# A change to a kernel

A Trainium2 kernel in raw Bass. Each change is traced through the code before it is run; then its result is given, and at the end why.

## The inputs

From the reference program:

~~~python
kernel_name = 'mk_flamingo_gated_d1_seqx_r4_ab3ac4'
~~~

The reference program's inputs, by name, type and shape:

~~~text
x: float32 [4, 512, 512]
ctx_2048: float32 [4, 512, 512]
g_xattn: float32 [1]
g_ffn: float32 [1]
L0_ffn_Wg: float32 [512, 8]
L0_ffn_w1: float32 [8, 512, 2048]
L0_ffn_w2: float32 [8, 2048, 512]
~~~

## The kernel

This version passes the check below. Parts that the changes do not touch are left out, as marked.

~~~python
from contextlib import ExitStack
import concourse.bass as bass
from concourse import mybir
F32 = mybir.dt.float32
F16 = mybir.dt.float16
I32 = mybir.dt.int32
ALU = mybir.AluOpType
ACT = mybir.ActivationFunctionType
X = mybir.AxisListType.X
P = 128
B, T, D = 4, 512, 512
E, F = 8, 2048
S = B * T
C = 640
MT = T // P
NT = S // P
KD = D // P
NF = F // P
NS = C // P
WIDE = 512
FULL = WIDE // P
REST = C - WIDE
EPS = 1e-5
FP8_MAX = 448.0
ACT_EPS, W_EPS = 1e-4, 1e-6
EXPONENT = 0x7F800000
TOP_MANTISSA = 0x00400000
SNAP = 2.0 ** 20
SNAP_MIN = 1.5 * 2.0 ** 14
W_TOP = 32.0
W_LEAST = 2.0 ** -100
GATE_SCALE = 2.0 ** 14
SKIP = 4096.0
def need(eng, sem, value):
    if not isinstance(value, int) or value > 0:
        eng.wait_ge(sem, value)
def alone(eng, sem):
    eng.sem_inc(sem, 1)
class Chain:
    def __init__(self, eng, sem, base, steps):
        self.eng, self.sem, self.base, self.steps, self.n = eng, sem, base, steps, 0
    def step(self, ins):
        ins.then_inc(self.sem, 1)
        self.n += 1
        self.eng.wait_ge(self.sem, self.base + self.n)
    def end(self):
        assert self.n == self.steps, (self.n, self.steps)
def build(nc, x, ctx_in, g_xattn, g_ffn, wg, w1, w2, out, xsplit):
    with ExitStack() as stack:
        def sb(name, shape, dt):
            return stack.enter_context(nc.sbuf_tensor(name, shape, dt))
        def ps(name, shape, dt):
            return stack.enter_context(nc.psum_tensor(name, shape, dt))
        def sem(name):
            return stack.enter_context(nc.semaphore(name))
# ... lines 56 to 65 left out
        w1_split = sb("w1_split", [P, 2, KD, F], F16)
        KB = 256
        region = sb("region", [P, 102 * KB], F32)
        def cut(start_kib, kib, dt=F32):
            piece = region[:, start_kib * KB:(start_kib + kib) * KB]
            return piece if dt == F32 else piece.bitcast(dt)
        w2_split = cut(0, 32, F16).rearrange("p (h f d) -> p h f d", h=2, f=NF)
        hidden = cut(32, 40, F16).rearrange("p (h f c) -> p h f c", h=2, f=NF)
        xT = cut(72, 10, F16).rearrange("p (j c) -> p j c", j=2 * KD)
        x_slots = cut(82, 10, F16).rearrange("p (s c) -> p s c", s=NS)
        acc = cut(92, 10).rearrange("p (s d) -> p s d", s=NS)
# ... lines 77 to 89 left out
        ident16 = sb("ident16", [P, P], F16)
        before = sb("before", [P, P], F16)
        ones16 = sb("ones16", [P, P], F16)
# ... lines 93 to 120 left out
        loads = sb("loads", [P, E], I32)
# ... lines 122 to 128 left out
        empty = sb("empty", [P, NS], F32)
        row_next = sb("row_next", [P, NS], I32)
        back_next = sb("back_next", [P, NS], I32)
        back_now = sb("back_now", [P, NS], I32)
        gate_next = sb("gate_next", [P, NS], F32)
        gate_now = sb("gate_now", [P, NS], F32)
        top1 = sb("top1", [P, NF], F32)
        top2 = sb("top2", [P, KD], F32)
        peak = sb("peak", [P, 2], F32)
        peak_all = sb("peak_all", [P, 2], F32)
        unit = sb("unit", [P, 2], F32)
        w_scale = sb("w_scale", [P, 2], F32)
        w_unscale = sb("w_unscale", [P, 2], F32)
        above = cut(32, 4).rearrange("p (i e f) -> p i e f", i=NT, e=E)
        equal = cut(36, 4).rearrange("p (i e f) -> p i e f", i=NT, e=E)
        mm1 = [ps(f"mm1_{i}", [P, 2, 512], F32) for i in range(2)]
        mm2 = [ps(f"mm2_{i}", [P, D], F32) for i in range(2)]
        marks_ps = ps("marks_ps", [P, 512], F32)
        xT_ps = ps("xT_ps", [P, 2 * KD, P], F16)
        def products(f):
            return mm1[f % 2][:, :, :].rearrange("p c h -> p (c h)")[:, 0:C]
        turn = [mm1[k // 2][:, k % 2, :] for k in range(KD)]
        prod = [mm2[0][:, :], mm2[1][:, :], xT_ps[:, :, :].rearrange("p j t -> p (j t)").bitcast(F32), marks_ps[:, :]]
        xT_banks = [xT_ps, mm2[0][:, :].bitcast(F16).rearrange("p (j t) -> p j t", j=2 * KD)]
        gates_ps = turn[0][0:E, :]
        logit_ps = turn[1][:, 0:MT * E].rearrange("p (m e) -> p m e", m=MT)
        within_ps = marks_ps[:, 0:NT * E].rearrange("p (i e) -> p i e", i=NT)
# ... lines 156 to 159 left out
        x_up_ready x_upped c_up_ready c_upped x_rounded ln1 var1 std1_ready centred ctop ctop_all xq_ready cq_ready xT_turned cT_turned xqT_ready
        cqT_ready prod_done prod_read ln2 var2 std2_ready norm_scale xn_ready xn_hi split_ready
        xnT_turned xnT_ready gates_done gates_kept logits_done logits_read route exp_in exp_out chosen_ready counts_done loads_ready
        pool_passed dve_passed pe_passed picked onehot_ready found_done found_read idx_ready
        peak1_in peak1_out peak2_in peak2_out scale1_ready scale2_ready scaling
        peaked now_ready w1_hi w1_lo w2_hi w2_lo mm1_done hidden_hi hidden_done mm2_done combined
        turned_slots xT_ready""".split()
        q = {n: sem(n) for n in names}
        w1_in = [q[f"w1_in{k}"] for k in range(KD)]
        w2_in = [q[f"w2_in{k}"] for k in range(KD)]
        x_got = [sem(f"x_got{s}") for s in range(NS)]
        acc_got = [sem(f"acc_got{s}") for s in range(NS)]
        rows_back = [sem(f"rows_back{s}") for s in range(NS)]
        LN1_STEPS, LN1_HEAD, LN2_STEPS = 19, 2, 7
        FIND_STEPS, SCALE_STEPS = 3, 3
        WF = NF // KD
        block = stack.enter_context(nc.Block())
        @block.sync
        def _(sp):
            sp.dma_start(x_all[:, 0:MT, :], x_t[:, 0:MT, :]).then_inc(q["x_first"], 16)
            sp.dma_start(cq.rearrange("p (m d) -> p m d", m=MT), ctx_t[0]).then_inc(q["ctx_landed"], 16)
            sp.dma_start(x_all[:, MT:NT, :], x_t[:, MT:NT, :]).then_inc(q["x_rest"], 16)
            def load_w1(e, after):
                for k in range(KD):
                    if after is not None:
                        sp.wait_ge(q["w1_lo"], after + k + 1)
                    sp.dma_start(w1_stage[:, k, :], w1_t[e, :, k, :]).then_inc(w1_in[k], 16)
            def load_w2(e, after):
                for k in range(KD):
                    if after is not None:
                        sp.wait_ge(q["w2_lo"], after + WF * (k + 1))
                    sp.dma_start(w2_stage[:, WF * k:WF * (k + 1), :],
                                 w2_t[e, :, WF * k:WF * (k + 1), :]).then_inc(w2_in[k], 16)
            def load_context(b):
                sp.wait_ge(q["cT_turned"], b * KD)
                sp.dma_start(cq.rearrange("p (m d) -> p m d", m=MT), ctx_t[b]).then_inc(q["ctx_landed"], 16)
            def store(b):
                sp.wait_ge(q["split_ready"], b + 1)
                sp.dma_start(out_t[b], x_all[:, bass.ds(b * MT, MT), :]).then_inc(q["rows_out"], 16)
                sp.dma_start(xsplit_t[b], xn_split.rearrange("p m h d -> p m (h d)")).then_inc(q["split_out"], 16)
                sp.wait_ge(q["split_out"], 16 * b + 16)
                sp.sem_inc(q["split_free"], 1)
            sp.sem_inc(q["split_free"], 1)
            load_context(1)
            load_w1(0, None)
            load_w2(0, None)
            with nc.sync.Fori(1, B - 1) as b:
                load_context(b + 1)
                store(b - 1)
            store(B - 2)
            store(B - 1)
            sp.wait_ge(x_got[NS - 1], 16)
            with nc.sync.Fori(0, E - 1) as e:
                load_w1(e + 1, e * KD)
                load_w2(e + 1, e * NF)
        @block.gpsimd
        def _(pool):
# ... lines 217 to 234 left out
            def context_peaks(b):
                pool.wait_ge(q["ctop"], b + 1)
                alone(pool, q["pool_passed"])
                nc.gpsimd.partition_all_reduce(c_all[:, :], c_top[:, :], P,
                                               bass.bass_isa.ReduceOp.max).then_inc(q["ctop_all"], 1)
            def low_rows(b):
                pool.wait_ge(q["xn_hi"], b + 1)
                alone(pool, q["pool_passed"])
                nc.gpsimd.tensor_tensor(xn_split[:, :, 1, :], xn[:, :, :], xn_split[:, :, 0, :],
                                        ALU.subtract).then_inc(q["split_ready"], 1)
            def context_up(b):
                pool.wait_ge(q["c_up_ready"], b + 1)
                alone(pool, q["pool_passed"])
                parts = cq.rearrange("p (j d) -> p j d", d=P)
                nc.gpsimd.tensor_tensor(parts, parts, c_up[:, :].unsqueeze(2).broadcast_to([P, MT * KD, P]),
                                        ALU.mult).then_inc(q["c_upped"], 1)
            for b in range(2):
                context_peaks(b)
# ... lines 253 to 257 left out
            def weight_peak(j, n):
                pool.wait_ge(q[f"peak{j + 1}_in"], n + 1)
                alone(pool, q["pool_passed"])
                nc.gpsimd.partition_all_reduce(peak_all[:, j:j + 1], peak[:, j:j + 1], P,
                                               bass.bass_isa.ReduceOp.max).then_inc(q[f"peak{j + 1}_out"], 1)
            def gather_x(n):
                pool.wait_ge(q["idx_ready"], n + 1)
                alone(pool, q["pool_passed"])
                for s in range(NS):
                    pool.indirect_dma_start(
                        x_slots[:, s, :], None, xsplit,
                        bass.IndirectOffsetOnAxis(ap=row_next[:, s:s + 1], axis=0)).then_inc(x_got[s], 16)
            def gather_acc():
                for s in range(NS):
                    pool.indirect_dma_start(
                        acc[:, s, :], None, out_rows,
                        bass.IndirectOffsetOnAxis(ap=row_next[:, s:s + 1], axis=0)).then_inc(acc_got[s], 16)
            def scatter(e, s):
                pool.wait_ge(q["combined"], e * NS + s + 2)
                alone(pool, q["pool_passed"])
                pool.indirect_dma_start(
                    out_rows, bass.IndirectOffsetOnAxis(ap=back_now[:, s:s + 1], axis=0), acc[:, s, :], None,
                    bounds_check=S - 1, oob_is_err=False).then_inc(rows_back[s], 16)
            low_rows(B - 2)
            weight_peak(0, 0)
            low_rows(B - 1)
            weight_peak(1, 0)
            pool.wait_ge(q["rows_out"], 16 * B)
            pool.wait_ge(q["split_out"], 16 * B)
            gather_x(0)
            gather_acc()
            with nc.gpsimd.Fori(0, E - 1) as e:
                weight_peak(0, e + 1)
                gather_x(e + 1)
                for s in range(KD - 1):
                    scatter(e, s)
                weight_peak(1, e + 1)
                for s in range(KD - 1, NS):
                    scatter(e, s)
                for s in range(NS):
                    pool.wait_ge(rows_back[s], 16 * e + 16)
                    alone(pool, q["pool_passed"])
                gather_acc()
            for s in range(NS):
                scatter(E - 1, s)
            for s in range(NS):
                pool.wait_ge(rows_back[s], 16 * E)
        @block.tensor
        def _(pe):
            def turn_inputs(b):
                pe.wait_ge(q["cq_ready"], b + 1)
                for k in range(KD):
                    for m in range(MT):
                        mm = pe.transpose(turn[k][:, m * P:(m + 1) * P], cq[:, (m * KD + k) * P:(m * KD + k + 1) * P],
                                          ident32[:, :])
                    mm.then_inc(q["cT_turned"], 1)
                pe.wait_ge(q["xq_ready"], b + 1)
                for k in range(KD):
                    pe.wait_ge(q["cqT_ready"], b * KD + k + 1)
                    for m in range(MT):
                        mm = pe.transpose(turn[k][:, m * P:(m + 1) * P], xq[:, (m * KD + k) * P:(m * KD + k + 1) * P],
                                          ident32[:, :])
                    mm.then_inc(q["xT_turned"], 1)
                pe.wait_ge(q["xqT_ready"], b * KD + KD)
            def attend(b):
                for m in range(MT):
                    need(pe, q["prod_read"], (b - 1) * MT + m + 1)
                    for k in range(KD):
                        mm = pe.matmul(prod[m], xqT[:, k, m * P:(m + 1) * P], cqT[:, k, :],
                                       start=(k == 0), stop=(k == KD - 1))
                    mm.then_inc(q["prod_done"], 1)
            def turn_logits(b):
                pe.wait_ge(q["gates_kept"], b + 1)
                alone(pe, q["pe_passed"])
                for m in range(MT):
                    mm = pe.transpose(logit_ps[:, m, :], gates[:, m * P:(m + 1) * P], ident32[0:E, 0:E])
                mm.then_inc(q["logits_done"], 1)
            def router(b, first=False):
                pe.wait_ge(q["xn_ready"], b + 1)
                for k in range(KD):
                    for m in range(MT):
                        mm = pe.transpose(turn[k][:, m * P:(m + 1) * P], xn[:, m, k * P:(k + 1) * P], ident32[:, :])
                    mm.then_inc(q["xnT_turned"], 1)
                pe.wait_ge(q["xnT_ready"], b * KD + KD)
                if not first:
                    turn_logits(b - 1)
                for k in range(KD):
                    mm = pe.matmul(gates_ps, wg_sb[:, k, :], xnT[:, k, :], start=(k == 0), stop=(k == KD - 1))
                mm.then_inc(q["gates_done"], 1)
            pe.wait_ge(q["consts"], 1)
            def logits_taken(b):
                pe.wait_ge(q["gates_kept"], b + 1)
                pe.wait_ge(q["logits_read"], b + 1)
# ... lines 351 to 367 left out
            pe.matmul(marks_ps[:, 0:NT * E], before[:, :], flat, start=True, stop=True)
            pe.matmul(mm1[0][:, 0, 0:NT * E], ones16[:, :], flat, start=True, stop=True).then_inc(q["counts_done"], 1)
            def find(n, i):
                if i == 0:
                    pe.wait_ge(q["found_read"], n + 1)
                pe.wait_ge(q["onehot_ready"], n * NT + i + 1)
                for s in range(NS):
                    mm = pe.matmul(found_ps[:, s, :], onehot[:, i % 2, s * P:(s + 1) * P], marks_now[:, i, :],
                                   start=(i == 0 and s == 0), stop=(i == NT - 1), skip_group_check=True)
                mm.then_inc(q["found_done"], 1)
            def turn_slots(n, s, into=xT_ps, free=None):
                pe.wait_ge(x_got[s], 16 * n + 16)
                need(pe, q["xT_ready"], n * NS + s if free is None else free)
                for j in range(2 * KD):
                    mm = pe.transpose(into[:, j, :], x_slots[:, s, j * P:(j + 1) * P], ident16[:, :])
                mm.then_inc(q["turned_slots"], 1)
            for i in range(NT):
                find(0, i)
            for s in range(NS):
                turn_slots(0, s, xT_banks[s % 2], s - 1)
            def expert(e, last, rest):
                pe.wait_ge(q["w1_lo"], e * KD + KD)
                pe.wait_ge(q["xT_ready"], e * NS + NS)
                blocks = [(0, WIDE)] + ([(WIDE, rest)] if rest else [])
                for f in range(NF):
                    pe.wait_ge(q["hidden_done"], e * NF + f + 1)
                    cols = slice(f * P, (f + 1) * P)
                    for k in range(KD):
                        for wh, xh in ((0, 0), (0, 1), (1, 0)):
                            for start, size in blocks:
                                mm = pe.matmul(products(f)[:, start:start + size], w1_split[:, wh, k, cols],
                                               xT[:, xh * KD + k, start:start + size],
                                               start=(k == 0 and wh + xh == 0), stop=(k == KD - 1 and wh == 1))
                    mm.then_inc(q["mm1_done"], 1)
                    if not last:
                        find(e + 1, f)
                for s in range(NS if rest else FULL):
                    if s != 1:
                        pe.wait_ge(q["combined"], e * NS + max(s, 1))
                    for f in range(NF):
                        if not last and f % (NF // 2) == 0 and 3 <= 2 * s + f // (NF // 2) < 3 + NS:
                            turn_slots(e + 1, 2 * s + f // (NF // 2) - 3)
                        if s == 0:
                            pe.wait_ge(q["w2_lo"], e * NF + f + 1)
                            pe.wait_ge(q["hidden_done"], e * NF + f + 3)
                        for hh, wh in ((0, 0), (0, 1), (1, 0)):
                            mm = pe.matmul(mm2[s % 2][:, :], hidden[:, hh, f, s * P:(s + 1) * P], w2_split[:, wh, f, :],
                                           start=(f == 0 and hh + wh == 0), stop=(f == NF - 1 and hh == 1))
                    mm.then_inc(q["mm2_done"], 1)
                if not rest:
                    pe.wait_ge(q["combined"], e * NS + FULL)
                    pe.matmul(mm2[FULL % 2][:, 0:E], ident16[:, :], ones16[:, 0:E], start=True,
                              stop=True).then_inc(q["mm2_done"], 1)
            def expert_by_load(e, last):
                load = pe.value_load(loads[0:1, bass.ds(e, 1)], min_val=0, max_val=S)
                with pe.If(load <= WIDE):
                    expert(e, last, 0)
                with pe.Else():
                    with pe.If(load <= WIDE + REST // 2):
                        expert(e, last, REST // 2)
                    with pe.Else():
                        expert(e, last, REST)
            pe.wait_ge(q["loads_ready"], 1)
            with nc.tensor.Fori(0, E - 1) as e:
                expert_by_load(e, False)
            expert_by_load(E - 1, True)
        @block.scalar
        def _(act):
            act.sem_inc(q["logits_read"], 1)
            def x_tile(b, m):
                return x_all[:, bass.ds(b * MT + m, 1), :].rearrange("p o d -> p (o d)")
            def split_w1(n, k):
                act.wait_ge(q["scale1_ready"], n + 1)
                nc.scalar.activation(w1_split[:, 0, k, :], w1_stage[:, k, :], ACT.Copy,
                                     scale=w_scale[:, 0:1]).then_inc(q["w1_hi"], 1)
            def copy_turned(b, turned, done, dst):
                for k in range(KD):
                    act.wait_ge(turned, b * KD + k + 1)
                    nc.scalar.activation(dst[:, k, :], turn[k], ACT.Copy).then_inc(done, 1)
            def centre(b):
                act.wait_ge(q["var1"], b + 1)
                nc.scalar.activation(std[:, :], var_eps[:, :], ACT.Sqrt).then_inc(q["std1_ready"], 1)
                for m in range(MT):
                    last = nc.scalar.activation(xq[:, m * D:(m + 1) * D], x_tile(b, m), ACT.Identity,
                                                bias=neg_mean[:, m:m + 1])
                last.then_inc(q["centred"], 1)
            def normalise(b):
                act.wait_ge(q["var2"], b + 1)
                nc.scalar.activation(std_b[:, :], var_eps2[:, :], ACT.Sqrt).then_inc(q["std2_ready"], 1)
                act.wait_ge(q["norm_scale"], b + 1)
                need(act, q["split_ready"], b)
                for m in range(MT):
                    last = nc.scalar.activation(xn[:, m, :], x_tile(b, m), ACT.Identity, bias=shift[:, m:m + 1],
                                                scale=rstd_b[:, m:m + 1])
                last.then_inc(q["xn_ready"], 1)
            def halve(b):
                act.wait_ge(q["split_free"], b + 1)
                act.wait_ge(q["xn_ready"], b + 1)
                nc.scalar.activation(xn_split[:, :, 0, :], xn[:, :, :], ACT.Copy).then_inc(q["xn_hi"], 1)
            def keep_gates(b):
                act.wait_ge(q["gates_done"], b + 1)
                nc.scalar.activation(gates, gates_ps, ACT.Copy).then_inc(q["gates_kept"], 1)
            def keep_logits(b):
                act.wait_ge(q["logits_done"], b + 1)
                nc.scalar.activation(logits[:, bass.ds(b * MT, MT), :], logit_ps, ACT.Copy).then_inc(q["logits_read"], 1)
            def up(b):
                act.wait_ge(q["x_up_ready"], b + 1)
                for j in range(MT * KD):
                    last = nc.scalar.activation(xq[:, j * P:(j + 1) * P], xq[:, j * P:(j + 1) * P], ACT.Copy,
                                                scale=x_up[:, j // KD, j % KD:j % KD + 1])
                last.then_inc(q["x_upped"], 1)
            def down(b):
                act.wait_ge(q["x_rounded"], b + 1)
                for j in range(MT * KD):
                    last = nc.scalar.activation(xq[:, j * P:(j + 1) * P], xq[:, j * P:(j + 1) * P], ACT.Copy,
                                                scale=x_deq[:, j // KD, j % KD:j % KD + 1])
                last.then_inc(q["xq_ready"], 1)
                copy_turned(b, q["xT_turned"], q["xqT_ready"], xqT)
            centre(0)
            up(0)
            act.wait_ge(q["consts_in"], 48)
            nc.scalar.activation(tanhs[:, :], gains[:, :], ACT.Tanh).then_inc(q["tanh_ready"], 1)
            down(0)
            centre(1)
            def keep(b):
                if b > 0:
                    keep_logits(b - 1)
                keep_gates(b)
# ... lines 496 to 514 left out
            split_w1(0, 1)
            act.wait_ge(q["exp_in"], 1)
            nc.scalar.activation(prob[:, :, :], prob[:, :, :], ACT.Exp).then_inc(q["exp_out"], 1)
            split_w1(0, 2)
            split_w1(0, 3)
            def copy_slots(n, s, bank=xT_ps):
                act.wait_ge(q["turned_slots"], n * NS + s + 1)
                nc.scalar.activation(xT[:, :, s * P:(s + 1) * P], bank[:, :, :], ACT.Copy).then_inc(q["xT_ready"], 1)
            for s in range(NS):
                copy_slots(0, s, xT_banks[s % 2])
            def expert(e, last):
                for f in range(NF):
                    act.wait_ge(q["mm1_done"], e * NF + f + 1)
                    nc.scalar.activation(hidden[:, 0, f, :], products(f), ACT.Relu).then_inc(q["hidden_hi"], 1)
                    if f == 0:
                        act.wait_ge(q["scale2_ready"], e + 1)
                    nc.scalar.activation(w2_split[:, 0, f, :], w2_stage[:, f, :], ACT.Copy,
                                         scale=w_scale[:, 1:2]).then_inc(q["w2_hi"], 1)
                if not last:
                    for s in range(NS):
                        if s < KD:
                            split_w1(e + 1, s)
                        copy_slots(e + 1, s)
            with nc.scalar.Fori(0, E - 1) as e:
                expert(e, False)
            expert(E - 1, True)
        @block.vector
        def _(dve):
            V = nc.vector
            dve.sem_inc(q["hidden_done"], 2)
            dve.sem_inc(q["combined"], 1)
            dve.sem_inc(q["found_read"], 1)
            def x_tile(b, m):
                return x_all[:, bass.ds(b * MT + m, 1), :].rearrange("p o d -> p (o d)")
            def over(ap, n):
                return ap.unsqueeze(len(ap.shape)).broadcast_to(list(ap.shape) + [n])
            def blocks(ap):
                return ap.rearrange("p (j d) -> p j d", d=P)
            def round_fp8(ch, data, done=None):
                ch.step(V.tensor_scalar(snap.bitcast(I32), data.bitcast(I32), EXPONENT, TOP_MANTISSA,
                                        ALU.bitwise_and, ALU.bitwise_or))
                ch.step(V.tensor_scalar(snap, snap, SNAP, SNAP_MIN, ALU.mult, ALU.max))
                ch.step(V.tensor_tensor(data, data, snap, ALU.add))
                last = V.tensor_tensor(data, data, snap, ALU.subtract)
                if done is None:
                    ch.step(last)
                else:
                    last.then_inc(done, 1)
            def refine(ch, var, start, work, result):
                ch.step(V.reciprocal(work, start))
                ch.step(V.tensor_tensor(work, var, work, ALU.mult))
                ch.step(V.tensor_tensor(work, start, work, ALU.add))
                ch.step(V.reciprocal(work, work))
                ch.step(V.tensor_scalar(result, work, 2.0, None, ALU.mult))
            def context_top(b):
                dve.wait_ge(q["ctx_landed"], 16 * b + 16)
                V.tensor_reduce(c_top[:, :], blocks(cq), X, ALU.max, apply_absolute_value=True).then_inc(q["ctop"], 1)
            def statistics(b, landed):
                ch = Chain(dve, q["ln1"], b * LN1_STEPS, LN1_HEAD)
# ... lines 574 to 581 left out
                V.tensor_scalar(neg_mean[:, :], mv[:, :, 0], -1.0, None, ALU.mult)
                V.tensor_scalar(var_eps[:, :], mv[:, :, 1], EPS, None, ALU.add).then_inc(q["var1"], 1)
                ch.end()
            def quantise(b):
# ... lines 586 to 609 left out
            def scale_context(b):
                for k in range(KD):
                    dve.wait_ge(q["cT_turned"], b * KD + k + 1)
                    V.tensor_tensor(blocks(cqT[:, k, :]), blocks(turn[k]), over(c_deq[:, :, k], P),
                                    ALU.mult).then_inc(q["cqT_ready"], 1)
# ... lines 615 to 637 left out
            def w_peak(n, j):
                parts = (top1, top2)[j]
                V.tensor_reduce(peak[:, j:j + 1], parts[:, :], X, ALU.max).then_inc(q[f"peak{j + 1}_in"], 1)
            def w_scales(n, j, steps):
                ch = Chain(dve, q["scaling"], steps, SCALE_STEPS)
                dve.wait_ge(q[f"peak{j + 1}_out"], n + 1)
                u = unit[:, j:j + 1]
                ch.step(V.tensor_scalar(u, peak_all[:, j:j + 1], W_LEAST, None, ALU.max))
                ch.step(V.tensor_scalar(u.bitcast(I32), u.bitcast(I32), EXPONENT, None, ALU.bitwise_and))
                V.tensor_scalar(w_unscale[:, j:j + 1], u, 1.0 / W_TOP, None, ALU.mult)
                ch.step(V.reciprocal(w_scale[:, j:j + 1], u))
                V.tensor_scalar(w_scale[:, j:j + 1], w_scale[:, j:j + 1], W_TOP, None,
                                ALU.mult).then_inc(q[f"scale{j + 1}_ready"], 1)
                ch.end()
            def peak_w1(n, i):
                if i % (NF // KD) == 0:
                    dve.wait_ge(w1_in[i // (NF // KD)], 16 * n + 16)
                part = w1_stage[:, i // (NF // KD), :].rearrange("p (j f) -> p j f", j=NF // KD)[:, i % (NF // KD), :]
                return V.tensor_reduce(top1[:, i:i + 1], part, X, ALU.max, apply_absolute_value=True)
            def peak_w2(n, k):
                dve.wait_ge(w2_in[k], 16 * n + 16)
                return V.tensor_reduce(top2[:, k:k + 1], w2_stage[:, WF * k:WF * (k + 1), :].rearrange(
                    "p f d -> p (f d)"), X, ALU.max, apply_absolute_value=True)
            def low_w1(n, k):
                dve.wait_ge(q["w1_hi"], n * KD + k + 1)
                V.scalar_tensor_tensor(w1_split[:, 1, k, :], w1_stage[:, k, :], w_scale[:, 0:1], w1_split[:, 0, k, :],
                                       ALU.mult, ALU.subtract).then_inc(q["w1_lo"], 1)
# ... lines 665 to 694 left out
            ch.step(V.tensor_reduce(row_a[:, :], logits[:, :, :], X, ALU.max))
            V.tensor_tensor(prob[:, :, :], logits[:, :, :], over(row_a[:, :], E), ALU.subtract).then_inc(q["exp_in"], 1)
            mine = over(logits[:, :, :], E)
            other = logits[:, :, :].unsqueeze(2).broadcast_to([P, NT, E, E])
# ... lines 699 to 712 left out
            step = 1
            while step < NT:
                V.tensor_copy(dst[:, 0:step, :], src[:, 0:step, :])
                ch.step(V.tensor_tensor(dst[:, step:NT, :], src[:, step:NT, :], src[:, 0:NT - step, :], ALU.add))
                src, dst, step = dst, src, 2 * step
            V.tensor_copy(loads[:, :], src[:, NT - 1, :]).then_inc(q["loads_ready"], 1)
            ch.step(V.tensor_tensor(dst[:, :, :], src[:, :, :], total_ps, ALU.subtract))
            ch.step(V.tensor_tensor(pos[:, :, :], dst[:, :, :], within_ps, ALU.add))
            ch.step(V.tensor_scalar(count_a[:, :, :], pos[:, :, :], float(C), None, ALU.is_lt))
            ch.step(V.tensor_tensor(chosen[:, :, :], chosen[:, :, :], count_a[:, :, :], ALU.mult))
            ch.step(V.scalar_tensor_tensor(pos[:, :, :], pos[:, :, :], 1.0, chosen[:, :, :], ALU.add, ALU.mult))
            V.tensor_scalar(slots[:, :, :].rearrange("p e i -> p i e"), pos[:, :, :], -1.0, None, ALU.add)
            ch.step(V.scalar_tensor_tensor(prob[:, :, :], prob[:, :, :], GATE_SCALE, chosen[:, :, :],
# ... lines 726 to 730 left out
            def pick(n, steps):
                V.tensor_copy(slot_now[:, :], slots[:, bass.ds(n, 1), :].rearrange("p o i -> p (o i)"))
                V.tensor_copy(marks_now[:, :, :].rearrange("p i c -> p (i c)"),
                              marks[:, bass.ds(n, 1), :, :].rearrange("p o i c -> p (o i c)")).then_inc(q["picked"], 1)
                dve.wait_ge(q["picked"], steps)
            def onehot_tile(n, i, free):
                if free is not None:
                    dve.wait_ge(q["found_done"], free)
                V.tensor_scalar(onehot[:, i % 2, :], slot_iota[:, :], slot_now[:, i:i + 1], None,
                                ALU.is_equal).then_inc(q["onehot_ready"], 1)
            def read_list(n):
                ch = Chain(dve, q["ln1"], B * LN1_STEPS + n * FIND_STEPS, FIND_STEPS)
                dve.wait_ge(q["found_done"], n * NT + NT)
                V.tensor_copy(found[:, :, :], found_ps).then_inc(q["found_read"], 1)
                dve.wait_ge(q["found_read"], n + 2)
                V.tensor_scalar(empty[:, :], found[:, :, 0], 0.0, SKIP, ALU.is_equal, ALU.mult)
                ch.step(V.tensor_scalar(row_next[:, :], found[:, :, 0], -1.0, 0.0, ALU.add, ALU.max))
                ch.step(V.tensor_tensor(gate_next[:, :], found[:, :, 1], found[:, :, 2], ALU.add))
                V.scalar_tensor_tensor(back_next[:, :], found[:, :, 0], -1.0, empty[:, :], ALU.add, ALU.add)
                ch.step(V.tensor_scalar(gate_next[:, :], gate_next[:, :], tanhs[:, 1:2], None, ALU.mult))
                V.tensor_scalar(gate_next[:, :], gate_next[:, :], 1.0 / GATE_SCALE, None,
                                ALU.mult).then_inc(q["idx_ready"], 1)
                ch.end()
            pick(0, 3)
# ... lines 755 to 762 left out
            def expert(e, last):
                n = e + 1
                if not last:
                    pick(n, e + 4)
                    onehot_tile(n, 0, n * NT - 1)
                for f in range(NF):
                    if not last and f + 1 < NT:
                        onehot_tile(n, f + 1, n * NT + f)
                    dve.wait_ge(q["hidden_hi"], e * NF + f + 1)
                    V.scalar_tensor_tensor(hidden[:, 1, f, :], products(f), 0.0, hidden[:, 0, f, :],
                                           ALU.max, ALU.subtract).then_inc(q["hidden_done"], 1)
                    dve.wait_ge(q["w2_hi"], e * NF + f + 1)
                    V.scalar_tensor_tensor(w2_split[:, 1, f, :], w2_stage[:, f, :], w_scale[:, 1:2],
                                           w2_split[:, 0, f, :], ALU.mult, ALU.subtract).then_inc(q["w2_lo"], 1)
                    if not last:
                        ins = peak_w1(n, f)
                        if f == NF - 1:
                            ins.then_inc(q["peaked"], 1)
                            dve.wait_ge(q["peaked"], e * 2 + 1)
                            w_peak(n, 0)
                for s in range(NS):
                    dve.wait_ge(acc_got[s], 16 * e + 16)
                V.tensor_scalar(gate_now[:, :], gate_next[:, :], w_unscale[:, 0:1], w_unscale[:, 1:2],
                                ALU.mult, ALU.mult)
                V.tensor_copy(back_now[:, :], back_next[:, :]).then_inc(q["now_ready"], 1)
                dve.wait_ge(q["now_ready"], e + 1)
                if not last:
                    read_list(n)
                    w_scales(n, 0, (e + 1) * 2 * SCALE_STEPS)
                for s in range(NS):
                    if not last:
                        if s < KD:
                            low_w1(n, s)
                            ins = peak_w2(n, s)
                        if s == KD - 1:
                            ins.then_inc(q["peaked"], 1)
                            dve.wait_ge(q["peaked"], e * 2 + 2)
                            w_peak(n, 1)
                        if s == KD:
                            w_scales(n, 1, (e + 1) * 2 * SCALE_STEPS + SCALE_STEPS)
                    dve.wait_ge(q["mm2_done"], e * NS + s + 1)
                    V.scalar_tensor_tensor(acc[:, s, :], mm2[s % 2][:, :], gate_now[:, s:s + 1], acc[:, s, :],
                                           ALU.mult, ALU.add).then_inc(q["combined"], 1)
            with nc.vector.Fori(0, E - 1) as e:
                expert(e, False)
            expert(E - 1, True)
_INS = ["x", "ctx_2048", "g_xattn", "g_ffn", "L0_ffn_Wg", "L0_ffn_w1", "L0_ffn_w2"]
def kernel(**inputs):
    import numpy as np
# ... lines 812 to 815 left out
    for name in _INS:
        a = np.ascontiguousarray(inputs[name])
        arrays["in_" + name] = a
        args.append(nc.dram_tensor("in_" + name, a.shape, mybir.dt.from_np(a.dtype), kind="ExternalInput").ap())
    args.append(nc.dram_tensor("out_0", (B, T, D), F32, kind="ExternalOutput").ap())
    args.append(nc.dram_tensor("x_split", (S, 2 * D), F16, kind="Internal").ap())
# ... lines 822 to 824 left out
~~~

## The check

Each version is built for the chip and then run in the instruction-level simulator with its race detector on. The run must end, and the outputs must be finite and agree with the reference within bounds. A version can fail by a data race, a semaphore race, a deadlock, NaN or inf, wrong values, a read of memory that it has not written, or a refusal by the build. The simulator fills memory that was never written with NaN and refuses most reads of bytes that still belong to an earlier tile.

## Change 1, to the kernel above

~~~diff
--- before.py
+++ after.py
@@ -20,6 +20,9 @@
 WIDE = 512
 FULL = WIDE // P
 REST = C - WIDE
+PART = 32
+PARTS = REST // PART
+ORDER = [0, 1, FULL, 2, 3]
 EPS = 1e-5
 FP8_MAX = 448.0
 ACT_EPS, W_EPS = 1e-4, 1e-6
@@ -132,6 +135,8 @@
         back_now = sb("back_now", [P, NS], I32)
         gate_next = sb("gate_next", [P, NS], F32)
         gate_now = sb("gate_now", [P, NS], F32)
+        gate_rest = sb("gate_rest", [P, 2], F32)
+        is_small = sb("is_small", [P, E], F32)
         top1 = sb("top1", [P, NF], F32)
         top2 = sb("top2", [P, KD], F32)
         peak = sb("peak", [P, 2], F32)
@@ -146,7 +151,9 @@
         marks_ps = ps("marks_ps", [P, 512], F32)
         xT_ps = ps("xT_ps", [P, 2 * KD, P], F16)
         def products(f):
-            return mm1[f % 2][:, :, :].rearrange("p c h -> p (c h)")[:, 0:C]
+            return mm1[0][:, f % 2, :]
+        rest1 = mm1[1][:, 0, :].rearrange("p (f c) -> p f c", f=NF)
+        rest2 = mm1[1][:, 1, :]
         turn = [mm1[k // 2][:, k % 2, :] for k in range(KD)]
         prod = [mm2[0][:, :], mm2[1][:, :], xT_ps[:, :, :].rearrange("p j t -> p (j t)").bitcast(F32), marks_ps[:, :]]
         xT_banks = [xT_ps, mm2[0][:, :].bitcast(F16).rearrange("p (j t) -> p j t", j=2 * KD)]
@@ -163,7 +170,7 @@
         pool_passed dve_passed pe_passed picked onehot_ready found_done found_read idx_ready
         peak1_in peak1_out peak2_in peak2_out scale1_ready scale2_ready scaling
         peaked now_ready w1_hi w1_lo w2_hi w2_lo mm1_done hidden_hi hidden_done mm2_done combined
-        turned_slots xT_ready""".split()
+        turned_slots xT_ready rest_first rest_more rest_hi rest_lo rest2_done rest2_read rest_sum""".split()
         q = {n: sem(n) for n in names}
         w1_in = [q[f"w1_in{k}"] for k in range(KD)]
         w2_in = [q[f"w2_in{k}"] for k in range(KD)]
@@ -273,7 +280,7 @@
                         acc[:, s, :], None, out_rows,
                         bass.IndirectOffsetOnAxis(ap=row_next[:, s:s + 1], axis=0)).then_inc(acc_got[s], 16)
             def scatter(e, s):
-                pool.wait_ge(q["combined"], e * NS + s + 2)
+                pool.wait_ge(q["combined"], e * NS + ORDER.index(s) + 2)
                 alone(pool, q["pool_passed"])
                 pool.indirect_dma_start(
                     out_rows, bass.IndirectOffsetOnAxis(ap=back_now[:, s:s + 1], axis=0), acc[:, s, :], None,
@@ -289,16 +296,15 @@
             with nc.gpsimd.Fori(0, E - 1) as e:
                 weight_peak(0, e + 1)
                 gather_x(e + 1)
-                for s in range(KD - 1):
-                    scatter(e, s)
+                scatter(e, ORDER[0])
                 weight_peak(1, e + 1)
-                for s in range(KD - 1, NS):
+                for s in ORDER[1:]:
                     scatter(e, s)
                 for s in range(NS):
                     pool.wait_ge(rows_back[s], 16 * e + 16)
                     alone(pool, q["pool_passed"])
                 gather_acc()
-            for s in range(NS):
+            for s in ORDER:
                 scatter(E - 1, s)
             for s in range(NS):
                 pool.wait_ge(rows_back[s], 16 * E)
@@ -385,52 +391,103 @@
                 find(0, i)
             for s in range(NS):
                 turn_slots(0, s, xT_banks[s % 2], s - 1)
-            def expert(e, last, rest):
+            PASSES = ((0, 0), (0, 1), (1, 0))
+            def first_rest(c, step=None):
+                start = WIDE + PART * c
+                for f in range(NF):
+                    for k in range(KD):
+                        for wh, xh in PASSES:
+                            mm = pe.matmul(rest1[:, f, :], w1_split[:, wh, k, f * P:(f + 1) * P],
+                                           xT[:, xh * KD + k, bass.ds(start, PART)],
+                                           start=(k == 0 and wh + xh == 0), stop=(k == KD - 1 and wh == 1))
+                    if step is not None:
+                        step(f)
+                return mm
+            def second(e, s, last, first=0, end=NF, extra=None):
+                if first == 0:
+                    pe.wait_ge(q["combined"], e * NS + (1 if s < 2 else ORDER.index(s - 2) + 2))
+                for f in range(first, end):
+                    if s == 0:
+                        pe.wait_ge(q["w2_lo"], e * NF + f + 1)
+                        pe.wait_ge(q["hidden_done"], e * NF + f + 3)
+                    if not last and s >= 2 and f % 4 == 2:
+                        n = (s - 2) * 4 + f // 4
+                        if n < NS:
+                            turn_slots(e + 1, n)
+                    for hh, wh in PASSES:
+                        mm = pe.matmul(mm2[s % 2][:, :], hidden[:, hh, f, s * P:(s + 1) * P], w2_split[:, wh, f, :],
+                                       start=(f == 0 and hh + wh == 0), stop=(f == NF - 1 and hh == 1))
+                if end == NF:
+                    mm.then_inc(q["mm2_done"], 1)
+            def bump(name):
+                pe.matmul(rest2[:, 0:E], ident16[:, :], ones16[:, 0:E], start=True, stop=True).then_inc(q[name], 1)
+            def no_rest(e, last):
+                pe.wait_ge(q["rest2_read"], e + 1)
+                bump("rest_first")
+                for c in range(1, PARTS):
+                    bump("rest_more")
+                bump("rest2_done")
+                second(e, 1, last)
+            def some_rest(e, last):
+                pe.wait_ge(q["rest_lo"], e * PARTS + 1)
+                def with_second(f):
+                    if f % 2 == 1:
+                        second(e, 1, last, f // 2, f // 2 + 1)
+                first_rest(0, with_second).then_inc(q["rest_first"], 1)
+            def small_rest(e, last):
+                pe.wait_ge(q["rest2_read"], e + 1)
+                for c in range(1, PARTS):
+                    bump("rest_more")
+                second(e, 1, last, NF // 2, NF)
+                pe.wait_ge(q["rest_lo"], e * PARTS + 2)
+                for f in range(0, NF, PARTS):
+                    for hh, wh in PASSES:
+                        for g in range(PARTS):
+                            mm = pe.matmul(rest2[PART * g:PART * (g + 1), :], hidden[:, hh, f + g, WIDE:WIDE + PART],
+                                           w2_split[:, wh, f + g, :], start=(f == 0 and hh + wh == 0),
+                                           stop=(f + PARTS >= NF and hh == 1))
+                mm.then_inc(q["rest2_done"], 1)
+            def large_rest(e, last):
+                with nc.tensor.Fori(1, PARTS) as c:
+                    pe.wait_ge(q["rest_lo"], e * PARTS + c + 1)
+                    first_rest(c).then_inc(q["rest_more"], 1)
+                second(e, 1, last, NF // 2, NF)
+                pe.wait_ge(q["rest2_read"], e + 1)
+                pe.wait_ge(q["rest_lo"], e * PARTS + PARTS + 1)
+                for f in range(NF):
+                    for hh, wh in PASSES:
+                        mm = pe.matmul(rest2, hidden[:, hh, f, WIDE:C], w2_split[:, wh, f, :],
+                                       start=(f == 0 and hh + wh == 0), stop=(f == NF - 1 and hh == 1))
+                mm.then_inc(q["rest2_done"], 1)
+            def expert(e, last):
                 pe.wait_ge(q["w1_lo"], e * KD + KD)
                 pe.wait_ge(q["xT_ready"], e * NS + NS)
-                blocks = [(0, WIDE)] + ([(WIDE, rest)] if rest else [])
                 for f in range(NF):
                     pe.wait_ge(q["hidden_done"], e * NF + f + 1)
-                    cols = slice(f * P, (f + 1) * P)
                     for k in range(KD):
-                        for wh, xh in ((0, 0), (0, 1), (1, 0)):
-                            for start, size in blocks:
-                                mm = pe.matmul(products(f)[:, start:start + size], w1_split[:, wh, k, cols],
-                                               xT[:, xh * KD + k, start:start + size],
-                                               start=(k == 0 and wh + xh == 0), stop=(k == KD - 1 and wh == 1))
+                        for wh, xh in PASSES:
+                            mm = pe.matmul(products(f), w1_split[:, wh, k, f * P:(f + 1) * P], xT[:, xh * KD + k, 0:WIDE],
+                                           start=(k == 0 and wh + xh == 0), stop=(k == KD - 1 and wh == 1))
                     mm.then_inc(q["mm1_done"], 1)
                     if not last:
                         find(e + 1, f)
-                for s in range(NS if rest else FULL):
-                    if s != 1:
-                        pe.wait_ge(q["combined"], e * NS + max(s, 1))
-                    for f in range(NF):
-                        if not last and f % (NF // 2) == 0 and 3 <= 2 * s + f // (NF // 2) < 3 + NS:
-                            turn_slots(e + 1, 2 * s + f // (NF // 2) - 3)
-                        if s == 0:
-                            pe.wait_ge(q["w2_lo"], e * NF + f + 1)
-                            pe.wait_ge(q["hidden_done"], e * NF + f + 3)
-                        for hh, wh in ((0, 0), (0, 1), (1, 0)):
-                            mm = pe.matmul(mm2[s % 2][:, :], hidden[:, hh, f, s * P:(s + 1) * P], w2_split[:, wh, f, :],
-                                           start=(f == 0 and hh + wh == 0), stop=(f == NF - 1 and hh == 1))
-                    mm.then_inc(q["mm2_done"], 1)
-                if not rest:
-                    pe.wait_ge(q["combined"], e * NS + FULL)
-                    pe.matmul(mm2[FULL % 2][:, 0:E], ident16[:, :], ones16[:, 0:E], start=True,
-                              stop=True).then_inc(q["mm2_done"], 1)
-            def expert_by_load(e, last):
-                load = pe.value_load(loads[0:1, bass.ds(e, 1)], min_val=0, max_val=S)
+                    if f == 1:
+                        load = pe.value_load(loads[0:1, bass.ds(e, 1)], min_val=0, max_val=S)
+                second(e, 0, last)
                 with pe.If(load <= WIDE):
-                    expert(e, last, 0)
+                    no_rest(e, last)
                 with pe.Else():
-                    with pe.If(load <= WIDE + REST // 2):
-                        expert(e, last, REST // 2)
+                    some_rest(e, last)
+                    with pe.If(load <= WIDE + PART):
+                        small_rest(e, last)
                     with pe.Else():
-                        expert(e, last, REST)
+                        large_rest(e, last)
+                second(e, 2, last)
+                second(e, 3, last)
             pe.wait_ge(q["loads_ready"], 1)
             with nc.tensor.Fori(0, E - 1) as e:
-                expert_by_load(e, False)
-            expert_by_load(E - 1, True)
+                expert(e, False)
+            expert(E - 1, True)
         @block.scalar
         def _(act):
             act.sem_inc(q["logits_read"], 1)
@@ -525,15 +582,23 @@
             def expert(e, last):
                 for f in range(NF):
                     act.wait_ge(q["mm1_done"], e * NF + f + 1)
-                    nc.scalar.activation(hidden[:, 0, f, :], products(f), ACT.Relu).then_inc(q["hidden_hi"], 1)
+                    nc.scalar.activation(hidden[:, 0, f, 0:WIDE], products(f), ACT.Relu).then_inc(q["hidden_hi"], 1)
                     if f == 0:
                         act.wait_ge(q["scale2_ready"], e + 1)
                     nc.scalar.activation(w2_split[:, 0, f, :], w2_stage[:, f, :], ACT.Copy,
                                          scale=w_scale[:, 1:2]).then_inc(q["w2_hi"], 1)
+                for c in range(PARTS):
+                    if c == 0:
+                        act.wait_ge(q["rest_first"], e + 1)
+                    else:
+                        act.wait_ge(q["rest_more"], e * (PARTS - 1) + c)
+                    act.wait_ge(q["rest_lo"], e * PARTS + c + 1)
+                    nc.scalar.activation(hidden[:, 0, :, WIDE + PART * c:WIDE + PART * (c + 1)], rest1,
+                                         ACT.Relu).then_inc(q["rest_hi"], 1)
                 if not last:
+                    for s in range(KD):
+                        split_w1(e + 1, s)
                     for s in range(NS):
-                        if s < KD:
-                            split_w1(e + 1, s)
                         copy_slots(e + 1, s)
             with nc.scalar.Fori(0, E - 1) as e:
                 expert(e, False)
@@ -544,6 +609,8 @@
             dve.sem_inc(q["hidden_done"], 2)
             dve.sem_inc(q["combined"], 1)
             dve.sem_inc(q["found_read"], 1)
+            dve.sem_inc(q["rest_lo"], 1)
+            dve.sem_inc(q["rest2_read"], 1)
             def x_tile(b, m):
                 return x_all[:, bass.ds(b * MT + m, 1), :].rearrange("p o d -> p (o d)")
             def over(ap, n):
@@ -716,6 +783,7 @@
                 ch.step(V.tensor_tensor(dst[:, step:NT, :], src[:, step:NT, :], src[:, 0:NT - step, :], ALU.add))
                 src, dst, step = dst, src, 2 * step
             V.tensor_copy(loads[:, :], src[:, NT - 1, :]).then_inc(q["loads_ready"], 1)
+            V.tensor_scalar(is_small[:, :], src[:, NT - 1, :], float(WIDE + PART), None, ALU.is_le)
             ch.step(V.tensor_tensor(dst[:, :, :], src[:, :, :], total_ps, ALU.subtract))
             ch.step(V.tensor_tensor(pos[:, :, :], dst[:, :, :], within_ps, ALU.add))
             ch.step(V.tensor_scalar(count_a[:, :, :], pos[:, :, :], float(C), None, ALU.is_lt))
@@ -769,7 +837,7 @@
                     if not last and f + 1 < NT:
                         onehot_tile(n, f + 1, n * NT + f)
                     dve.wait_ge(q["hidden_hi"], e * NF + f + 1)
-                    V.scalar_tensor_tensor(hidden[:, 1, f, :], products(f), 0.0, hidden[:, 0, f, :],
+                    V.scalar_tensor_tensor(hidden[:, 1, f, 0:WIDE], products(f), 0.0, hidden[:, 0, f, 0:WIDE],
                                            ALU.max, ALU.subtract).then_inc(q["hidden_done"], 1)
                     dve.wait_ge(q["w2_hi"], e * NF + f + 1)
                     V.scalar_tensor_tensor(w2_split[:, 1, f, :], w2_stage[:, f, :], w_scale[:, 1:2],
@@ -780,29 +848,63 @@
                             ins.then_inc(q["peaked"], 1)
                             dve.wait_ge(q["peaked"], e * 2 + 1)
                             w_peak(n, 0)
+                def combine(s):
+                    dve.wait_ge(q["mm2_done"], e * FULL + s + 1)
+                    V.scalar_tensor_tensor(acc[:, s, :], mm2[s % 2][:, :], gate_now[:, s:s + 1], acc[:, s, :],
+                                           ALU.mult, ALU.add).then_inc(q["combined"], 1)
+                def low_rest(c):
+                    dve.wait_ge(q["rest_hi"], e * PARTS + c + 1)
+                    piece = slice(WIDE + PART * c, WIDE + PART * (c + 1))
+                    V.scalar_tensor_tensor(hidden[:, 1, :, piece], rest1, 0.0, hidden[:, 0, :, piece],
+                                           ALU.max, ALU.subtract).then_inc(q["rest_lo"], 1)
+                def combine_rest():
+                    dve.wait_ge(q["rest2_done"], e + 1)
+                    ch = Chain(dve, q["rest_sum"], e * PARTS, PARTS)
+                    ch.step(V.scalar_tensor_tensor(acc[:, FULL, :], rest2, gate_rest[:, 1:2], acc[:, FULL, :],
+                                                   ALU.mult, ALU.add))
+                    for g in range(PARTS):
+                        ins = V.scalar_tensor_tensor(acc[0:PART, FULL, :], rest2[PART * g:PART * (g + 1), :],
+                                                     gate_rest[0:PART, 0:1], acc[0:PART, FULL, :], ALU.mult, ALU.add)
+                        if g < PARTS - 1:
+                            ch.step(ins)
+                        else:
+                            ins.then_inc(q["combined"], 1)
+                    ch.end()
+                    dve.wait_ge(q["combined"], e * NS + ORDER.index(FULL) + 2)
+                    alone(dve, q["rest2_read"])
                 for s in range(NS):
                     dve.wait_ge(acc_got[s], 16 * e + 16)
-                V.tensor_scalar(gate_now[:, :], gate_next[:, :], w_unscale[:, 0:1], w_unscale[:, 1:2],
-                                ALU.mult, ALU.mult)
-                V.tensor_copy(back_now[:, :], back_next[:, :]).then_inc(q["now_ready"], 1)
-                dve.wait_ge(q["now_ready"], e + 1)
+                ch = Chain(dve, q["now_ready"], e * 3, 3)
+                V.tensor_copy(back_now[:, :], back_next[:, :])
+                ch.step(V.tensor_scalar(gate_now[:, :], gate_next[:, :], w_unscale[:, 0:1], w_unscale[:, 1:2],
+                                        ALU.mult, ALU.mult))
+                ch.step(V.tensor_tensor(gate_rest[:, 0:1], gate_now[:, FULL:NS], is_small[:, bass.ds(e, 1)], ALU.mult))
+                ch.step(V.tensor_tensor(gate_rest[:, 1:2], gate_now[:, FULL:NS], gate_rest[:, 0:1], ALU.subtract))
+                ch.end()
                 if not last:
                     read_list(n)
                     w_scales(n, 0, (e + 1) * 2 * SCALE_STEPS)
-                for s in range(NS):
-                    if not last:
-                        if s < KD:
-                            low_w1(n, s)
-                            ins = peak_w2(n, s)
-                        if s == KD - 1:
-                            ins.then_inc(q["peaked"], 1)
-                            dve.wait_ge(q["peaked"], e * 2 + 2)
-                            w_peak(n, 1)
-                        if s == KD:
-                            w_scales(n, 1, (e + 1) * 2 * SCALE_STEPS + SCALE_STEPS)
-                    dve.wait_ge(q["mm2_done"], e * NS + s + 1)
-                    V.scalar_tensor_tensor(acc[:, s, :], mm2[s % 2][:, :], gate_now[:, s:s + 1], acc[:, s, :],
-                                           ALU.mult, ALU.add).then_inc(q["combined"], 1)
+                    peak_w2(n, 0)
+                    peak_w2(n, 1)
+                combine(0)
+                for c in range(PARTS):
+                    low_rest(c)
+                if not last:
+                    peak_w2(n, 2)
+                    peak_w2(n, 3).then_inc(q["peaked"], 1)
+                    dve.wait_ge(q["peaked"], e * 2 + 2)
+                    w_peak(n, 1)
+                combine(1)
+                combine_rest()
+                if not last:
+                    low_w1(n, 0)
+                    low_w1(n, 1)
+                combine(2)
+                if not last:
+                    w_scales(n, 1, (e + 1) * 2 * SCALE_STEPS + SCALE_STEPS)
+                    low_w1(n, 2)
+                    low_w1(n, 3)
+                combine(3)
             with nc.vector.Fori(0, E - 1) as e:
                 expert(e, False)
             expert(E - 1, True)
~~~

### Trace

1. The diff, hunk by hunk.
- Constants: `PART = 32`, `PARTS = 4`, `ORDER = [0, 1, 4, 2, 3]`.
- New SBUF tensors `gate_rest` [P,2] and `is_small` [P,8].
- `products(f)` becomes one bank of `mm1[0]`; `rest1` is bank 0 of `mm1[1]` as [P,16,32], `rest2` is bank 1.
- Seven new semaphores: `rest_first`, `rest_more`, `rest_hi`, `rest_lo`, `rest2_done`, `rest2_read`, `rest_sum`.
- Pool: `scatter` waits by `ORDER.index(s)` and runs in `ORDER`.
- PE: `expert` splits into `first_rest`, `second`, `bump`, `no_rest`, `some_rest`, `small_rest`, `large_rest`; `value_load` moves to `f == 1`.
- ACT: Relu on columns 0:512, four Relus of `rest1`, then `split_w1`, then `copy_slots`.
- DVE: `rest_lo` and `rest2_read` start at 1; `is_small` is written; `combine`, `low_rest`, `combine_rest` and a `now_ready` chain replace the slot loop.

2. Counts per expert. `mm2_done` rises 4 times (s = 0 to 3) in every branch; `combine` waits `e * FULL + s + 1`, which agrees. `combined` starts at 1 and rises 5 times, for slots 0, 1, 4, 2, 3. `second(0, 2)` waits 2 (`combine(0)` has read `mm2[0]`), `second(0, 3)` waits 3 (`combine(1)`). `second(1, 0)` waits 6, after all of expert 0. `scatter(0, 4)` waits 4, the third rise. `rest_first`, `rest_more`, `rest2_done` rise 1, 3, 1 in each branch; `rest_hi` and `rest_lo` rise 4. Does any of these waits ask too much? None does.

3. The chain in `combine_rest`: `Chain(dve, q["rest_sum"], e * PARTS, PARTS)`. One step for the wide update plus steps for g = 0, 1, 2 gives 4, so the assert in `end` holds. The bases are 0, 4, ..., 28. The `now_ready` chain has 3 steps on base `e * 3`, and the printed lines show no other use of that semaphore.

4. Which branch runs? There are 2048 tokens and 8 experts. With two experts per token the mean load is 512, and `C = 640` is 1.25 times that. The top-k lines are left out, so this is an inference from `C`; loads near 512 would put some experts in `no_rest` and others in `small_rest`.

5. `no_rest`, accesses to `rest2`. It runs `pe.wait_ge(q["rest2_read"], e + 1)` and then five bumps into `rest2[:, 0:E]`. DVE reads `rest2` only after `rest2_done`, and raises `rest2_read` after waiting on the `combined` rise of its last read. That pair is ordered. The bumps touch bank 1 while ACT and DVE read bank 0, so no bank is shared.

6. `no_rest`, accesses to `rest1`. PE writes nothing there, yet ACT runs `activation(hidden[:, 0, :, ...], rest1, ACT.Relu)` four times. Who wrote the bank before? `turn[2]` is `mm1[1][:, 0, :]` and `turn[3]` is `mm1[1][:, 1, :]`, both fully written by fp32 transposes of `xn`. The bytes are finite and written. ACT and DVE alternate on the bank through `rest_hi` and `rest_lo`: ACT c = 1 waits `rest_lo` 2, which `low_rest(0)` gives. The garbage in `hidden[..., 512:640]` is not consumed in this branch. In `combine_rest`, slot tile 4 is empty when the load is at most 512, so its gate is 0, and finite times 0 leaves `acc` unchanged. Those rows scatter to index 4095, above `bounds_check=S - 1`.

7. `small_rest`, accesses to `rest1`. `first_rest(0)` follows `rest_lo >= e * 4 + 1`, which all four `low_rest` of expert e−1 supply; each of those waited on `rest_hi`. The reads for c = 1 to 3 re-read the same finished bank. In `large_rest`, `first_rest(c)` waits `rest_lo >= e * 4 + c + 1`, after both readers of piece c−1, and ACT waits `rest_more >= 3e + c`. Both close.

8. Accumulation in `rest1`. Sixteen groups of 32 columns share one bank, each opening with `start`. The Trainium skill, page "PSUM — Partial Sum Buffer", states that a starting matmul clears the written-bits of its bank and quadrants but not the data, which harms only groups open at once. Here group f ends its 12 matmuls before f+1 starts, and `with_second` writes `mm2[1]`, another bank. In `small_rest` four groups are open in `rest2`, on partitions 0, 32, 64, 96; the same page calls groups in different quadrants independent. These are column tiles, with all 128 rows contracted.

9. Values in `small_rest`. Quadrant g sums f = g, g+4, g+8, g+12 for 32 tokens. `is_small` is 1 for a load up to 544, matching `load <= WIDE + PART`, so `gate_rest[:, 0]` is the gate and `gate_rest[:, 1]` is 0. The four narrow updates add the quadrants into `acc[0:32, 4, :]`. For a large load the roles swap. `is_small` is written before chained steps that wait on later DVE instructions, long before its first read.

10. Legality of the narrow update: `scalar_tensor_tensor(acc[0:PART, FULL, :], rest2[32g:32g+32, :], gate_rest[0:PART, 0:1], acc[0:PART, FULL, :])`. The Trainium skill, page "VectorE: DVE Perf Modes", states that the back end compares the start partitions of the SBUF inputs, pointer scalar included. Here those are `gate_rest` and `acc`, both at partition 0; the shifted operand is the only PSUM input. The refusal condition is not met.

11. Deadlock across engines, e = 0. DVE reaches `combine(0)` after the `acc_got` waits, `read_list(1)`, `w_scales(1, 0)` and `peak_w2(1, 0..1)`. The w2 loads need `w2_lo` 4 and 8 and come after `load_w1(1)` on SP, which needs `w1_lo` up to 4, already met before expert 0's matmuls. ACT's rest Relus need `low_rest`, which follows `combine(0)`; `second(0, 0)` precedes the branch. `w_peak(1, 1)` feeds Pool after `scatter(0, 0)`, needing `combined` 2. `turn_slots(1, n)` runs at s = 2 (n = 0 to 3) and s = 3 (n = 4), waiting on `copy_slots`, which follows four `split_w1` needing only `scale1_ready` 2. No cycle forms.

12. `w1_split` overwritten for expert e+1 while `first_rest` still reads it? ACT's `split_w1` follows its wait on the third `rest_more`, which rides on the last `first_rest` matmul or a later bump. The Trainium skill, page "TensorE: Matmul & The Clock Gate", states that matmuls end in program order. `low_w1` waits on `w1_hi`. `xT` is overwritten by `copy_slots` only after `turned_slots`, later on PE. `w_scale[:, 0:1]` is rewritten after `peak1_out`, as before.

13. `w_scales(n, 1)` rewrites `w_scale[:, 1:2]` and `w_unscale[:, 1:2]`. ACT's w2 copies ended (DVE waited all 16 `w2_hi`), and `gate_now` was chained earlier. The removed `now_ready` increment on the `back_now` copy: the copy now precedes three chained steps on the strict-FIFO DVE queue, before `read_list` rewrites `back_next` and before `combined` releases the scatter.

14. `hidden[..., 512:640]` for expert e+1 is written by ACT after `rest_first` of e+1, behind expert e's rest matmuls on PE. PE reads it after `rest_lo >= 4e + 2` (small) or `4e + 5` (large). In the small branch later pieces write columns 544 upward, disjoint from the read. `rest_lo` has one source at a time, DVE; `rest2_read` rises by a sequencer increment behind a completed wait.

15. Weighing. No certain fault appears. The build risks are the nested `Fori` inside `Else` with a register offset `bass.ds(start, PART)`, and `load` living across the loop body; a further risk is the group check on the four interleaved groups, on which the Trainium skill does not say. Partly left out: kernel, quantise, residual, statistics. The riskiest new access is the `rest1` bank shared by three engines, closed by `act.wait_ge(q["rest_lo"], e * PARTS + c + 1)` and the matching PE wait. The forecast is a pass.

Verdict before the run: it passes the check (chance of passing: 57 in 100).

### Result

The version passed the check. It also gave the right result on a Trainium2 chip.

## Why change 1 passed

A near version failed with a data race:

~~~text
PsumBankConflict: PSUM bank conflict (core 0): Activation READ(mm1_1) and the earlier DVE READ(mm1_1) both use PSUM bank 2, partitions 0-31, and nothing orders them: the earlier instruction is DVE instruction #408 and engine Activation is only synchronized with DVE instructions through #386.
[cut]
~~~

From that version to this one:

~~~diff
--- before.py
+++ after.py
@@ -593,4 +593,5 @@
                     else:
                         act.wait_ge(q["rest_more"], e * (PARTS - 1) + c)
+                    act.wait_ge(q["rest_lo"], e * PARTS + c + 1)
                     nc.scalar.activation(hidden[:, 0, :, WIDE + PART * c:WIDE + PART * (c + 1)], rest1,
                                          ACT.Relu).then_inc(q["rest_hi"], 1)
~~~

The weakest place is `rest1`, which is `mm1[1][:, 0, :]`. `mm1_0` takes banks 0 and 1, so this is the bank 2 of `mm1_1` that the message names. ACT reads it four times per expert, and DVE reads it four times in `low_rest`.

The rule comes from the PSUM page named in step 8: two engines on one bank and quadrant at once collide, even read against read, with an error status and wrong data. The message enforces the same rule.

`low_rest(c)` waits on `rest_hi`, which puts DVE after ACT's piece c. The reverse order needs `rest_lo`. In `large_rest`, PE supplies it, since `first_rest(c)` waits on `rest_lo` before raising `rest_more`. In `no_rest` and `small_rest`, `rest_more` comes from `bump`, which writes `rest2` and waits on no `low_rest` of this expert. There only `act.wait_ge(q["rest_lo"], e * PARTS + c + 1)` holds ACT back: for e = 0, c = 1 it asks for 2, the initial 1 plus `low_rest(0)`.

Without that line, ACT's Relu for piece c can overlap DVE's read for piece c−1. The message reports this kind of pair, an Activation read against an earlier DVE read in bank 2, and that wait is the only line that differs; the message does not give e or c. The near version on a chip: not run.

The trace in hindsight. Step 6 decided it: "ACT c = 1 waits `rest_lo` 2, which `low_rest(0)` gives"; step 15 named that wait as closing the riskiest access.



Step 4 was a guess from `C`, resting on left-out routing lines; the conflict in the near version implies that `no_rest` or `small_rest` executed, but no run shows that `large_rest` did. Step 13 took the order of the `back_now` copy from the DVE queue without naming a page; the race detector accepted it.

The result settles the build doubts of step 15: the nested `Fori` with `bass.ds(start, PART)` and the lifetime of `load` were both accepted.

To carry over. When a branch keeps semaphore counts level with dummy increments such as `bump`, check which orderings the real instructions carried that the dummies do not. For a PSUM bank and quadrant that ScalarE and VectorE read alternately, find what orders the two in each direction in every branch, since two unordered reads also collide.
